# A change to a kernel

A Trainium2 kernel in raw Bass. Each change is traced through the code before it is run; then its result is given, and at the end why.

## The inputs

The reference program's inputs, by name, type and shape:

~~~text
x: float32 [4, 256, 256]
ctx_2048: float32 [4, 512, 256]
mask_Bx1xSxS2_ff0: float32 [4, 1, 256, 512]
mask_BxS2_bf1: bool [4, 512]
mask_BxS2_ik0: int32 [4, 512]
L0_xattn_ln1_scale: float32 [256]
L0_xattn_ln1_offset: float32 [256]
L0_xattn_wq1: float32 [256, 2048]
L0_xattn_bq1: float32 [2048]
L0_xattn_wk1: float32 [256, 2048]
L0_xattn_bk1: float32 [2048]
L0_xattn_wv1: float32 [256, 2048]
L0_xattn_bv1: float32 [2048]
L0_xattn_wo1: float32 [2048, 256]
L0_xattn_bo1: float32 [256]
L0_xattn_bias_k1: float32 [1, 1, 16, 128]
L0_xattn_bias_v1: float32 [1, 1, 16, 128]
L0_xattn_ln2_scale: float32 [256]
L0_xattn_ln2_offset: float32 [256]
L0_xattn_wq2: float32 [256, 2048]
L0_xattn_bq2: float32 [2048]
L0_xattn_wk2: float32 [256, 2048]
L0_xattn_bk2: float32 [2048]
L0_xattn_wv2: float32 [256, 2048]
L0_xattn_bv2: float32 [2048]
L0_xattn_wo2: float32 [2048, 256]
L0_xattn_bo2: float32 [256]
L0_xattn_bias_k2: float32 [1, 1, 16, 128]
L0_xattn_bias_v2: float32 [1, 1, 16, 128]
L0_xattn_ln_mlp_scale: float32 [256]
L0_xattn_ln_mlp_offset: float32 [256]
L0_xattn_w_fc1: float32 [256, 1024]
L0_xattn_b_fc1: float32 [1024]
L0_xattn_w_fc2: float32 [1024, 256]
L0_xattn_b_fc2: float32 [256]
L1_xattn_Wq: float32 [256, 256]
L1_xattn_bq: float32 [256]
L1_xattn_Wk: float32 [256, 64]
L1_xattn_bk: float32 [64]
L1_xattn_Wv: float32 [256, 64]
L1_xattn_bv: float32 [64]
L1_xattn_Wo: float32 [256, 256]
L1_xattn_bo: float32 [256]
L1_xattn_gamma: float32 [256]
L1_xattn_beta: float32 [256]
L2_xattn_Wq: float32 [256, 256]
L2_xattn_Wk: float32 [256, 256]
L2_xattn_Wv: float32 [256, 256]
L2_xattn_Wo: float32 [256, 256]
L2_xattn_ln_gamma: float32 [256]
L2_xattn_ln_beta: float32 [256]
L2_xattn_gate: float32 [1]
L3_xattn_q_w: float32 [256, 256]
L3_xattn_q_b: float32 [256]
L3_xattn_kv_w: float32 [256, 512]
L3_xattn_kv_b: float32 [512]
L3_xattn_out_w: float32 [256, 256]
L3_xattn_out_b: float32 [256]
L3_xattn_postnorm_w: float32 [256]
L3_xattn_mlp_w1: float32 [256, 1024]
L3_xattn_mlp_b1: float32 [1024]
L3_xattn_mlp_w2: float32 [1024, 256]
L3_xattn_mlp_b2: float32 [256]
~~~

## The kernel

This version passes the check below. Parts that the changes do not touch are left out, as marked.

~~~python
import numpy as np
import concourse.bass as bass
from concourse import mybir
from contextlib import ExitStack
FP32 = mybir.dt.float32
FP32R = mybir.dt.float32r
INT32 = mybir.dt.int32
UINT8 = mybir.dt.uint8
ALU = mybir.AluOpType
ACT = mybir.ActivationFunctionType
AX = mybir.AxisListType
P = 128
B, Q, S, D = 4, 256, 512, 256
# ... lines 14 to 17 left out
QT = Q // P
ST = S // P
# ... lines 20 to 45 left out
def semaphores(nc, ctx, prefix=""):
# ... lines 47 to 50 left out
    def make(name):
        taken.append(nc.alloc_semaphore(prefix + name))
# ... lines 53 to 56 left out
    def __init__(self, nc, ctx):
        sb = lambda n, s, d=FP32: ctx.enter_context(nc.sbuf_tensor(n, s, d))
        self.ident = sb("ident", [P, P])
        self.xs = sb("xs", [P, XT, D])
        self.ctx_hi = sb("ctx_hi", [P, KD, C], FP32R)
        self.ctx_lo = sb("ctx_lo", [P, KD, C], FP32R)
        self.bank = [ctx.enter_context(nc.psum_tensor(f"bank{i}", [P, 2, 512], FP32)) for i in range(4)]
    def one(self, n):
        return self.bank[n // 2][:, n % 2, :]
# ... lines 66 to 68 left out
        sem = semaphores(nc, ctx)
        ctok = ctx.enter_context(nc.sbuf_tensor("ctok", [P, CT, D], FP32))
        ident_ready, x_loaded, turned, high_ready, low_ready = map(
            sem, ("ident_ready", "x_loaded", "ctx_turned", "ctx_high_ready", "ctx_low_ready"))
# ... lines 73 to 112 left out
class Steps:
    def __init__(self, per, ahead=0):
        self.per, self.ahead = per, ahead
    def after(self, i, n):
        return i * self.per + (self.ahead + n + 1)
# ... lines 118 to 128 left out
def attention0(nc, sh, packs, ln_cols, u_init, wq_dram, lk_dram, bq_lk_dram, passes=2, pairs=NP0):
# ... lines 130 to 132 left out
    n_mix = {x: n for n, x in enumerate(MIXES0)}
# ... lines 134 to 138 left out
    TILE = Steps(N0)
    DEN = Steps(2 * N0)
    TILE1 = Steps(N0, N0)
    with ExitStack() as ctx:
        sb = lambda n, s, d=FP32: ctx.enter_context(nc.sbuf_tensor(n, s, d))
        sem = semaphores(nc, ctx)
# ... lines 145 to 167 left out
        NPB = 4
        neg_max, total, learned_e, denom = (sb(n, [P, NPB]) for n in ("neg_max", "total", "learned_e", "denom"))
        probs = sb("probs", [P, NPB, S])
# ... lines 171 to 185 left out
        s_bank = lambda g: sh.one(g % 3)
# ... lines 187 to 304 left out
        def _(pe):
            def chunk(it, x):
# ... lines 307 to 322 left out
                else:
                    for j in range(2):
                        at = b * S + (2 * int(kind[1]) + j) * P
# ... lines 326 to 329 left out
            def mix(it, x):
                kind, b = x
                n = n_mix[x]
                pe.wait_ge(mix_ready, MX.after(it, n - 1))
                out = m_bank
                if kind == "u":
                    pe.wait_ge(learned_ready, it + 1)
                    pe.wait_ge(raw_o_loaded, (it + 1) * 16)
                    for hh in range(2):
                        last = pe.matmul(out[0:H0 + 1, 0:D], learned[:, hh, :],
                                         raw[:, (6 + hh) * D:(7 + hh) * D], start=hh == 0, stop=hh == 1)
                elif kind == "mix":
                    u, b = b, b // 2
                    hh = u % 2
                    pe.wait_ge(pt_ready, TILE1.after(it, 2 * u + 1))
                    pe.wait_ge(chunk_ready, CH1.after(it, n_chunk["v1", b]))
                    for s in range(ST):
                        last = mm3(pe, out[:, 0:Q], v_hi[:, b % 2, s, hh * P:(hh + 1) * P], v_lo[:, b % 2, s, hh * P:(hh + 1) * P],
                                   pt_hi[:, u % 2, s, :], pt_lo[:, u % 2, s, :], s == 0, s == ST - 1)
                else:
                    pe.wait_ge(o_split, it + 1)
                    pe.wait_ge(mix_ready, MX.after(it, n_mix["mix", 2 * b + 1]))
                    for qt in range(QT):
                        for hh in range(2):
                            last = mm3(pe, out[:, qt * D:(qt + 1) * D],
                                       o_hi[:, hh, qt * P:(qt + 1) * P], o_lo[:, hh, qt * P:(qt + 1) * P],
                                       w_hi[:, 6 + hh, :], w_lo[:, 6 + hh, :], hh == 0, hh == 1)
                last.then_inc(mix_done, 1)
            def scores(it, g):
                b, hh, qt = g // 4, g // 2 % 2, g % 2
                if g % 2 == 0:
                    pe.wait_ge(chunk_ready, CH1.after(it, n_chunk[f"k{hh}", b]))
                pe.wait_ge(exp_ready, TILE1.after(it, tile_before(g)))
                mm3(pe, s_bank(g), q_hi[:, b % 2, hh, qt * P:(qt + 1) * P], q_lo[:, b % 2, hh, qt * P:(qt + 1) * P],
                    k_hi[:, b % 2, hh, :], k_lo[:, b % 2, hh, :], True, True).then_inc(scores_ready, 1)
            def turn(it, g):
                pe.wait_ge(probs_ready, TILE.after(it, g))
                pe.wait_ge(pt_ready, TILE1.after(it, g - 2))
                for s in range(ST):
                    last = pe.transpose(t_bank(g)[:, s * P:(s + 1) * P], probs[:, g % NPB, s * P:(s + 1) * P], sh.ident[:])
                last.then_inc(turned, 1)
# ... lines 371 to 434 left out
        def _(act):
            def high(it, x):
# ... lines 437 to 441 left out
                if kind == "q":
                    for hh in range(2):
                        last = act.activation(q_hi[:, b % 2, hh, :], out[:, hh * Q:(hh + 1) * Q], ACT.Identity,
                                              bias=cols[:, hh:hh + 1])
# ... lines 446 to 456 left out
            def exp(it, g):
                act.wait_ge(max_ready, TILE1.after(it, g))
                act.wait_ge(turned, TILE1.after(it, g - NPB))
                act.wait_ge(learned_copied, TILE1.after(it, g - NPB))
                at = slice(g % NPB, g % NPB + 1)
                act.activation(probs[:, g % NPB, :], s_bank(g), ACT.Exp, bias=neg_max[:, at], scale=SC0,
                               accum_out=total[:, at]).then_inc(exp_ready, 1)
                b, hh, qt = g // 4, g // 2 % 2, g % 2
                act.activation(learned_e[:, at], lk_pair[:, b * QT + qt, hh:hh + 1], ACT.Exp, bias=neg_max[:, at],
                               scale=-1.0).then_inc(learned_e_ready, 1)
# ... lines 467 to 493 left out
            with act.Fori(0, passes) as a:
# ... lines 495 to 497 left out
                for k in range(KD):
                    act.wait_ge(h_turned, a * KD + k + 1)
                    act.activation(h_full[:, k, :].rearrange("p (h n) -> p h n", h=2), sh.bank[k][:], ACT.Identity,
                                   scale=lncol[:, 0, k:k + 1], bias=lncol[:, 1, k:k + 1]).then_inc(h_scaled, 1)
# ... lines 502 to 505 left out
                act.activation(lk_logit_t[:].rearrange("p (h n) -> p h n", h=2), sh.bank[0][0:H0], ACT.Identity,
                               bias=lk_bias[:], scale=-SC0).then_inc(lk_scaled, 1)
# ... lines 508 to 520 left out
        def _(dve):
# ... lines 522 to 553 left out
            def tile_max(it, g):
                b, hh, qt = g // 4, g // 2 % 2, g % 2
                if g == 0:
                    dve.wait_ge(pair_logit_ready, it + 1)
                dve.wait_ge(learned_e_ready, TILE1.after(it, g - NPB))
                dve.wait_ge(scores_ready, TILE.after(it, g))
                dve.wait_ge(max_ready, TILE1.after(it, g - 2))
                dve.nop().then_inc(waits_taken_dve, 1)
                dve.tensor_tensor_reduce(out=junk[:, g % 2, :], in0=s_bank(g), in1=zeros[:].broadcast_to([P, S]),
                                         scale=-SC0, scalar=lk_pair[:, b * QT + qt, hh:hh + 1],
                                         op0=ALU.add, op1=ALU.min,
                                         accum_out=neg_max[:, g % NPB:g % NPB + 1]).then_inc(max_ready, 1)
            def inverse_sum(it, g):
                dve.wait_ge(learned_e_ready, TILE1.after(it, g))
                dve.wait_ge(learned_copied, TILE1.after(it, g - NPB))
                at = slice(g % NPB, g % NPB + 1)
                dve.tensor_tensor(denom[:, at], total[:, at], learned_e[:, at], ALU.add).then_inc(denom_steps, 1)
                dve.wait_ge(denom_steps, DEN.after(it, 2 * g))
                dve.reciprocal(denom[:, at], denom[:, at]).then_inc(denom_steps, 1)
            def pt_low_part(it, g):
                u = g // 2
                dve.wait_ge(pt_high, TILE.after(it, g))
                part = slice(g % 2 * P, (g % 2 + 1) * P)
                dve.tensor_tensor(pt_lo[:, u % 2, :, part], t_bank(g).rearrange("p (s q) -> p s q", s=ST),
                                  pt_hi[:, u % 2, :, part].bitcast(FP32), ALU.subtract).then_inc(pt_ready, 1)
# ... lines 579 to 601 left out
            dve.nop().then_inc(chunk_ready, NC)
            dve.nop().then_inc(mix_ready, NM)
            dve.nop().then_inc(pt_ready, N0)
            dve.nop().then_inc(max_ready, N0)
            dve.nop().then_inc(xs_final, 1)
            dve.wait_ge(ones_ready, 2)
            with dve.Fori(0, passes) as a:
# ... lines 609 to 612 left out
                dve.nop().then_inc(waits_taken_dve, 1)
# ... lines 614 to 619 left out
                for t in range(XT):
                    dve.tensor_scalar(xn[:, t, :], sh.xs[:, t, :], mv[:, t, 0:1], rstd[:, t:t + 1],
                                      ALU.subtract, ALU.mult).then_inc(xn_ready, 1)
# ... lines 623 to 630 left out
                for n, x in enumerate(EARLY0):
                    low(a * pairs, x)
                    if n == 0:
                        dve.wait_ge(wq_all_loaded, (a + 1) * 48)
                        dve.nop().then_inc(waits_taken_dve, 1)
                    for k, h in products[n::len(EARLY0)]:
                        part = slice(h * HD0, (h + 1) * HD0)
                        dve.tensor_tensor_reduce(out=wq_all[:, k, part], in0=wq_all[:, k, part], in1=lk_rows[:, part],
                                                 scale=1.0, scalar=0.0, op0=ALU.mult, op1=ALU.add,
                                                 accum_out=wq_lk[:, k, h:h + 1])
                dve.tensor_tensor_reduce(out=bq_lk[:, 0, :], in0=bq_lk[:, 0, :], in1=bq_lk[:, 1, :],
                                         scale=-SC0, scalar=0.0, op0=ALU.mult, op1=ALU.add,
                                         accum_out=lk_bias[:]).then_inc(wq_lk_steps, 1)
                round_of(a * pairs, first=True)
                with dve.Fori(1, pairs - 1) as hp:
# ... lines 646 to 648 left out
                    low_mixed(a * pairs + (pairs - 1), x)
                for n in range(4):
                    dve.wait_ge(lp_out, a * 4 + n + 1)
# ... lines 652 to 658 stand in the diff
        self.KF = kv_heads * hd
        self.KK = -(-self.KF // P)
        self.KP = min(self.KF, P)
        self.W = 2 * D + 2 * self.KF
        self.GT = 8 * self.UQ
# ... lines 664 to 708 stand in the diff
    src_hi, src_lo = k_src
    with ExitStack() as ctx:
        sb = lambda n, s, d=FP32: ctx.enter_context(nc.sbuf_tensor(L.name + n, s, d))
        sem = semaphores(nc, ctx, L.name)
# ... lines 713 to 721 left out
        k_part = [sb(f"k_{n}", [P, L.KK, SK], FP32R) for n in ("hi", "lo")]
        q_stack = [sb(f"q_stack{i}", [ROWS, 4, Q], FP32R) for i in range(2)]
        k_stack = [sb(f"k_stack{i}", [ROWS, KH, SK], FP32R) for i in range(2)]
        values = sb("values", [P, KT, L.KVH, 32])
        pt = sb("pt", [P, 2, 4, KT, P])
        probs = sb("probs", [P, L.NPB, SK])
        if key_mask:
# ... lines 729 to 734 left out
        neg_max = sb("neg_max", [P, L.NPB])
        av_sb = sb("av_sb", [P, P])
        inv = sb("inv", [P, 4])
        attn, result = (w_raw[:, i, 0:QT * D].rearrange("p (t d) -> p t d", t=QT) for i in range(2))
        attn_hi, attn_lo = sb("attn_hi", [P, KD, Q], FP32R), sb("attn_lo", [P, KD, Q], FP32R)
        q_rows = nc.dram_tensor(L.name + "_q_rows", (B, 2, D, Q), FP32).ap()
# ... lines 741 to 768 stand in the diff
            def load_src(b):
                sp.dma_start(x_b[:], sh.xs[:, bass.ds(b * QT, QT), :]).then_inc(x_loaded, 16)
                for s_to, s_from in zip(src, (src_hi, src_lo)):
# ... lines 772 to 780 left out
            def store_keys(b, kk):
                sp.wait_ge(chunk_used, L.chunk_count(b - 1, ("k", (kk, L.parts - 1))))
# ... lines 783 to 785 left out
            def query_stack(b, qd):
                if qd == 0:
                    sp.wait_ge(queries_stored, (b + 1) * 32)
                for r in range(3):
                    sp.dma_start(q_stack[qd % 2][r * HD:(r + 1) * HD, :, :].bitcast(FP32),
                                 q_rows[bass.ds(b, 1), int(r == 2), qd * 4 * HD:(qd + 1) * 4 * HD, :]
                                 .rearrange("o (h d) q -> d (o h) q", d=HD)).then_inc(stack_loaded[qd % 2], 16)
            def key_stack(b, qd):
# ... lines 794 to 797 left out
                for r in range(3):
                    sp.dma_start(k_stack[qd % 2][r * HD:(r + 1) * HD, :, :].bitcast(FP32),
                                 k_rows[bass.ds(b, 1), int(r == 1), qd * KH * HD:(qd + 1) * KH * HD, :]
                                 .rearrange("o (h d) q -> d (o h) q", d=HD)).then_inc(stack_loaded[qd % 2], 16)
                if key_mask:
                    sp.dma_start(k_stack[qd % 2][ROWS - 1:ROWS, :, 0:S].bitcast(FP32),
                                 mask_row[:, bass.ds(b, 1), :].broadcast_to([1, KH, S])).then_inc(stack_loaded[qd % 2], 16)
            def round_of(b, last=False):
                for qd in range(1, UQ + 1):
                    if qd == UQ and last:
                        break
                    sp.wait_ge(scores_ready, SCORE.after(b, (qd - 1) * 8 - 1))
                    sp.nop().then_inc(waits_taken_sp, 1)
# ... lines 811 to 844 left out
        def _(pool):
# ... lines 846 to 849 left out
            if key_mask:
                for i in range(2):
                    pool.memset(q_stack[i][ROWS - 1:ROWS, :, :].bitcast(FP32), 1.0).then_inc(setup_done, 1)
            else:
                pool.nop().then_inc(setup_done, 2)
# ... lines 855 to 857 left out
            pool.memset(values[:, :, :, HD:HD + 1], 1.0).then_inc(setup_done, 1)
            pool.wait_ge(setup_done, STACKS_SET + 2)
            if key_mask:
# ... lines 861 to 866 stand in the diff
                kind, c = x
                c_bank = bank_of(x, start)
                if not start:
                    pe.wait_ge(chunk_used, L.chunk_count(it, x) - 1)
                if kind == "x":
                    pe.wait_ge(x_loaded, (it + 2) * 16)
                    for k in range(KD):
                        for t in range(QT):
                            last = pe.transpose(c_bank[:, k * Q + t * P:k * Q + (t + 1) * P],
                                                x_b[:, t, k * P:(k + 1) * P], sh.ident[:])
                elif kind == "q":
                    pe.wait_ge(w_split, 4)
                    pe.wait_ge(chunk_used, L.chunk_count(it, ("x", 0)))
                    for half in range(KD):
                        for k in range(KD):
                            at = slice(half * P, (half + 1) * P)
                            last = mm3(pe, c_bank[:, half * Q:(half + 1) * Q], w_hi[:, k, at], w_lo[:, k, at],
                                       src[0][:, k, S:S + Q], src[1][:, k, S:S + Q], k == 0, k == KD - 1)
                elif kind == "k":
                    kk, part = c
                    pe.wait_ge(src_loaded, (it + 2) * 32)
                    at = slice(D + kk * P, D + kk * P + L.KP)
                    keys = slice(part * PW, (part + 1) * PW)
                    for k in range(KD):
                        last = mm3(pe, c_bank[0:L.KP, 0:PW], w_hi[:, k, at], w_lo[:, k, at],
                                   src[0][:, k, keys], src[1][:, k, keys], k == 0, k == KD - 1)
                else:
                    at = slice(D + L.KF, D + 2 * L.KF)
                    for t in range(L.VC):
                        keys = slice((c * L.VC + t) * P, (c * L.VC + t + 1) * P)
                        for k in range(KD):
                            last = mm3(pe, c_bank[:, t * L.KF:(t + 1) * L.KF], src[0][:, k, keys], src[1][:, k, keys],
                                       w_hi[:, k, at], w_lo[:, k, at], k == 0, k == KD - 1)
                last.then_inc(chunk_done, 1)
            def scores(it, g):
                qd, qt, h = g // 8, g // 4 % 2, g % 4
                if g % 8 == 0:
                    pe.wait_ge(stack_loaded[qd % 2], stack_count(it, qd))
                pe.wait_ge(max_ready, TILE.after(it, g - L.NSB))
                for c in range(L.parts):
                    last = pe.matmul(s_bank(g)[:, c, :], q_stack[qd % 2][:, h, qt * P:(qt + 1) * P],
# ... lines 908 to 927 stand in the diff
                            head = (j // 2) * KH + h % KH
                            last = pe.matmul(m_bank[h * 32:(h + 1) * 32, 0:P], values[:, s, head, :],
                                             pt[:, j % 2, h, s, :], start=s == 0, stop=s == KT - 1)
                elif kind == "back":
                    last = pe.transpose(m_bank[:, 0:P], av_sb[:], sh.ident[:])
                elif kind == "turn":
                    for k in range(KD):
                        for t in range(QT):
                            last = pe.transpose(m_bank[:, k * Q + t * P:k * Q + (t + 1) * P],
                                                attn[:, t, k * P:(k + 1) * P], sh.ident[:])
                else:
                    at = slice(D + 2 * L.KF, 2 * D + 2 * L.KF)
                    for t in range(QT):
                        for k in range(KD):
                            last = mm3(pe, m_bank[:, t * D:(t + 1) * D],
                                       attn_hi[:, k, t * P:(t + 1) * P], attn_lo[:, k, t * P:(t + 1) * P],
# ... lines 944 to 963 stand in the diff
                chunk(-1, x, start=True)
            pe.wait_ge(chunk_used, len(L.early))
            for g in range(L.ahead):
                scores(0, g)
            round_of(0, first=True)
# ... lines 969 to 976 stand in the diff
                kind, c = x
                c_bank = bank_of(x, start)
                act.wait_ge(chunk_done, L.chunk_count(it, x))
                if kind == "x":
                    act.activation(src[0][:, :, S:S + Q], c_bank.rearrange("p (k q) -> p k q", k=KD), ACT.Copy)\
                       .then_inc(chunk_high, 1)
                elif kind == "q":
                    act.wait_ge(cols_ready, 1)
                    for half in range(KD):
                        last = act.activation(q_full[:, half, :], c_bank[:, half * Q:(half + 1) * Q], ACT.Identity,
                                              bias=cols[:, half:half + 1], scale=L.scale)
                    last.then_inc(chunk_high, 1)
                elif kind == "k":
                    kk, part = c
                    if not start:
                        act.wait_ge(keys_stored[kk], (it + 1) * 32)
                    act.activation(k_part[0][0:L.KP, kk, part * PW:(part + 1) * PW], c_bank[0:L.KP, 0:PW],
# ... lines 994 to 1014 stand in the diff
                    act.wait_ge(mix_done, MIX.after(it, L.n_mix[x]))
                    act.activation(av_sb[:], m_bank[:, 0:P], ACT.Copy).then_inc(mix_used, 1)
                elif kind == "turn":
# ... lines 1018 to 1038 stand in the diff
                act.dma_start(gate[:], gate_dram.partition_broadcast(P)).then_inc(small_loaded, 16)
            act.wait_ge(weights_loaded, 16)
            for k in range(KD):
                for n in range(2):
                    part = slice(n * (L.W // 2), (n + 1) * (L.W // 2))
                    act.activation(w_hi[:, k, part], w_raw[:, k, part], ACT.Copy).then_inc(w_high, 1)
            if L is L2:
                act.wait_ge(small_loaded, NSM * 16)
# ... lines 1047 to 1060 stand in the diff
                kind, c = x
                n = L.chunk_count(it, x)
                c_bank = bank_of(x, start)
                dve.wait_ge(chunk_high, n)
                if kind == "x":
                    dve.tensor_tensor(src[1][:, :, S:S + Q], c_bank.rearrange("p (k q) -> p k q", k=KD),
                                      src[0][:, :, S:S + Q].bitcast(FP32), ALU.subtract).then_inc(chunk_used, 1)
                elif kind == "q":
# ... lines 1069 to 1072 left out
                    dve.tensor_tensor(q_part[1][:], q_full[:], q_part[0][:].bitcast(FP32), ALU.subtract).then_inc(chunk_used, 1)
                elif kind == "k":
                    kk, part = c
                    keys = slice(part * PW, (part + 1) * PW)
                    dve.scalar_tensor_tensor(k_part[1][0:L.KP, kk, keys], c_bank[0:L.KP, 0:PW], cols[0:L.KP, 2 + kk:3 + kk],
                                             k_part[0][0:L.KP, kk, keys].bitcast(FP32), ALU.add, ALU.subtract)\
                       .then_inc(chunk_used, 1)
                else:
                    for t in range(L.VC):
                        last = dve.tensor_tensor(
                            values[:, c * L.VC + t, :, 0:HD],
                            c_bank[:, t * L.KF:(t + 1) * L.KF].rearrange("p (h d) -> p h d", d=HD),
                            rows[:, 0:L.KF].rearrange("p (h d) -> p h d", d=HD), ALU.add)
# ... lines 1086 to 1107 stand in the diff
                if kind == "back":
                    dve.wait_ge(mix_done, n)
                    by_head = m_bank[:, 0:P].rearrange("p (h d) -> p h d", h=4)
                    dve.reciprocal(inv[:], by_head[:, :, HD]).then_inc(inv_ready, 1)
                    dve.wait_ge(inv_ready, it * halves + j + 1)
                    at = (j // 2) * 4 * HD
                    dve.tensor_tensor(attn[:, j % 2, at:at + 4 * HD].rearrange("p (h d) -> p h d", h=4), by_head[:, :, 0:HD],
                                      inv[:].rearrange("p (h o) -> p h o", o=1).broadcast_to([P, 4, HD]), ALU.mult)\
                       .then_inc(mix_used, 1)
                elif kind == "turn":
                    dve.wait_ge(attn_high, it + 1)
                    dve.tensor_tensor(attn_lo[:], m_bank.rearrange("p (k q) -> p k q", k=KD), attn_hi[:].bitcast(FP32),
                                      ALU.subtract).then_inc(mix_used, 1)
                elif kind == "out":
                    dve.wait_ge(mix_done, n)
                    for t in range(QT):
                        last = dve.scalar_tensor_tensor(result[:, t, :], m_bank[:, t * D:(t + 1) * D], gate[:],
                                                        rows[:, L.KF:L.KF + D], ALU.mult, ALU.add)
                    last.then_inc(mix_used, 1)
                    dve.wait_ge(mix_used, USED.after(it, L.n_mix[x]))
                    at = bass.ds(it * QT, QT)
                    dve.tensor_tensor(dest[:, at, :], result, sh.xs[:, at, :], ALU.add).then_inc(result_ready, 1)
            def next_mask(it):
                dve.wait_ge(mask_loaded, (it + 1) * 16)
                dve.wait_ge(max_ready, TILE.after(it, -1))
# ... lines 1133 to 1155 stand in the diff
                    dve.wait_ge(w_high, 2 * k + n + 1)
                    part = slice(n * (L.W // 2), (n + 1) * (L.W // 2))
                    dve.tensor_tensor(w_lo[:, k, part], w_raw[:, k, part], w_hi[:, k, part].bitcast(FP32), ALU.subtract)\
                       .then_inc(w_split, 1)
            dve.wait_ge(small_loaded, NSM * 16)
            if L is not L2:
                dve.memset(gate[:], 1.0).then_inc(gate_ready, 1)
            dve.wait_ge(gate_ready, 1)
            dve.tensor_scalar(cols[:, 0:2], cols[:, 0:2], L.scale, None, ALU.mult).then_inc(cols_ready, 1)
            for x in L.early:
                chunk(-1, x, start=True)
                if x[0] == "x" and key_mask:
                    dve.wait_ge(mask_loaded, 16)
                    dve.tensor_scalar(mask_bias[:], mask_raw[:], 0.0, -MASKED, ALU.is_equal, ALU.mult).then_inc(mask_row_steps, 1)
# ... lines 1170 to 1183 stand in the diff
    for i, t in enumerate(tiles):
        dve.wait_ge(stats_done, i + 1)
        dve.bn_aggr(mv[:, t, :], stats[:, t, :]).then_inc(mv_ready, 1)
def norm_stream_and_context(nc, sh, rows_dram, ctx_dram, cols_dram, out_hi, out_lo):
    CT = C // P
    with ExitStack() as ctx:
        sb = lambda n, s, d=FP32: ctx.enter_context(nc.sbuf_tensor("n2" + n, s, d))
        sem = semaphores(nc, ctx, "n2")
# ... lines 1192 to 1194 left out
        (rows_loaded, x_stats_done, x_mv_ready, x_var_ready, x_root_ready, x_rstd_steps, x_normed, x_scaled_pool,
         x_scaled_dve) = map(sem, ("rows_loaded x_stats_done x_mv_ready x_var_ready x_root_ready x_rstd_steps x_normed "
                                   "x_scaled_pool x_scaled_dve").split())
# ... lines 1198 to 1202 left out
        cols_loaded, stats_done, mv_ready, var_ready, root_ready, rstd_steps, normed, turned, scaled, high, split = map(
            sem, "cols_loaded stats_done mv_ready var_ready root_ready rstd_steps normed turned scaled high split".split())
        ctx_loaded = [sem(f"ctx_loaded{b}") for b in range(B)]
# ... lines 1206 to 1214 left out
        def _(pe):
            for n in range(B * KD):
# ... lines 1217 to 1221 left out
                last.then_inc(turned, 1)
        @block.scalar
        def _(act):
            act.wait_ge(x_var_ready, 1)
            act.activation(x_root[:], x_var[:], ACT.Sqrt).then_inc(x_root_ready, 1)
            for b in range(B):
                at = slice(b * ST, (b + 1) * ST)
                act.wait_ge(var_ready, b + 1)
                act.activation(root[:, at], var[:, at], ACT.Sqrt).then_inc(root_ready, 1)
            act.wait_ge(cols_loaded, 16)
            for n in range(B * KD):
                act.wait_ge(turned, n + 1)
                if n >= 2:
                    act.wait_ge(split, n - 1)
                k = n % KD
                act.activation(full[:, n % 2, :], sh.one(n), ACT.Identity, scale=cols[:, 0, k:k + 1],
                               bias=cols[:, 1, k:k + 1]).then_inc(scaled, 1)
        @block.gpsimd
        def _(pool):
# ... lines 1241 to 1246 left out
            for n in range(B * KD):
                b, k = n // KD, n % KD
                pool.wait_ge(high, n + 1)
                pool.tensor_tensor(out_lo[:, k, b * S:(b + 1) * S], full[:, n % 2, :],
                                   out_hi[:, k, b * S:(b + 1) * S].bitcast(FP32), ALU.subtract).then_inc(split, 1)
        @block.vector
        def _(dve):
# ... lines 1254 to 1258 left out
            for t in range(XT):
                dve.tensor_scalar(sh.xs[:, t, :], sh.xs[:, t, :], x_mv[:, t, 0:1], x_rstd[:, t:t + 1],
                                  ALU.subtract, ALU.mult).then_inc(x_normed, 1)
            for b in range(B):
# ... lines 1263 to 1268 left out
                at = slice(b * ST, (b + 1) * ST)
                dve.wait_ge(mv_ready, (b + 1) * ST)
                dve.tensor_scalar(var[:, at], mv[:, at, 1], 1e-5, None, ALU.add).then_inc(var_ready, 1)
            for b in range(B):
                at = slice(b * ST, (b + 1) * ST)
# ... lines 1274 to 1290 left out
FT = FF // P
def mlp(nc, sh, name, tokens, gelu, rms, eps, w1_dram, w2_dram, cols_dram, b2_dram, out_dram=None):
    HT = T // 2
    with ExitStack() as ctx:
        sb = lambda n, s, d=FP32: ctx.enter_context(nc.sbuf_tensor(name + n, s, d))
        sem = semaphores(nc, ctx, name)
# ... lines 1297 to 1327 left out
        parts = [[w1[j][:, i // 2, i % 2 * 512:(i % 2 + 1) * 512] for i in range(4)] +
# ... lines 1329 to 1371 left out
        def _(act):
# ... lines 1373 to 1378 left out
            for n in range(4):
# ... lines 1380 to 1383 left out
                act.activation(h_full[:, n % 2, :], sh.one(n), ACT.Identity, scale=cols[:, FT + k:FT + k + 1],
                               bias=cols[:, FT + KD + k:FT + KD + k + 1]).then_inc(scaled, 1)
# ... lines 1386 to 1395 left out
        def _(dve):
# ... lines 1397 to 1415 left out
            for n in range(4):
                half, k = n // 2, n % 2
                to = [h[j][:, k, half * HT:(half + 1) * HT] for j in range(2)]
# ... lines 1419 to 1440 left out
def layer0_packs(get):
    packs = np.zeros((2 * NP0 + 1, P, PACK_W), np.float32)
    for a in range(2):
        w = {n: get(f"w{n}{a + 1}") for n in "qkvo"}
        small = [get(f"bq{a + 1}"), get(f"bk{a + 1}"), get(f"bias_v{a + 1}").reshape(-1), get(f"bv{a + 1}")]
        for hp in range(NP0):
            to, heads = packs[a * NP0 + hp], slice(hp * 2 * HD0, (hp + 1) * 2 * HD0)
# ... lines 1448 to 1474 left out
def layouts(get):
    l0 = lambda n: get("L0_xattn_" + n)
    l1 = lambda n: get("L1_xattn_" + n)
    l2 = lambda n: get("L2_xattn_" + n)
    l3 = lambda n: get("L3_xattn_" + n)
# ... lines 1480 to 1499 left out
def build(nc, ins, out):
    with ExitStack() as ctx:
        sh = Shared(nc, ctx)
# ... lines 1503 to 1507 left out
        with ExitStack() as of_layer2:
            normed = [of_layer2.enter_context(nc.sbuf_tensor(f"normed_{n}", [P, KD, C], FP32R)) for n in ("hi", "lo")]
# ... lines 1510 to 1528 left out
~~~

## The check

Each version is built for the chip and then run in the instruction-level simulator with its race detector on. The run must end, and the outputs must be finite and agree with the reference within bounds. A version can fail by a data race, a semaphore race, a deadlock, NaN or inf, wrong values, a read of memory that it has not written, or a refusal by the build. The simulator fills memory that was never written with NaN and refuses most reads of bytes that still belong to an earlier tile. The race detector takes semaphore waits and drains, with what follows from them, as order. Queue order serves between TensorE's matmuls and transposes, except in the row-tile case below; on another engine it does not order a compute instruction's write after an earlier compute instruction's read, whatever the distance. It also counts as data races, when nothing orders them, two engines on one PSUM bank and 32-partition quadrant, reads included; two matmuls from different row tiles of one tiling mode into one bank and quadrant; and two Pool instructions in which different Q7 cores both read or both write the same 16 partitions, the cores being counted from each operand's start partition. A wait on an engine's compute instruction covers its earlier compute instructions. Most reads of SBUF or PSUM bytes last written under another tensor's name are refused, padding included.

## Change 1, to the kernel above

~~~diff
--- before.py
+++ after.py
@@ -652,7 +652,7 @@
                     dve.tensor_tensor(sh.xs[:, 2 * n:2 * n + 2, :], sh.one(4 + n).rearrange("p (t d) -> p t d", t=2),
                                       sh.xs[:, 2 * n:2 * n + 2, :], ALU.add).then_inc(xs_final, 1)
 class Small:
-    def __init__(self, name, heads, hd, kv_heads, keys, scale, mix_from, early_from, early_step):
+    def __init__(self, name, heads, hd, kv_heads, keys, scale, values_at, early_from, early_step):
         self.name, self.NH, self.HD, self.KVH, self.SK, self.scale = name, heads, hd, kv_heads, keys, scale
         self.UQ = heads // 4
         self.KH = 4 * kv_heads // heads
@@ -664,45 +664,47 @@
         self.KT = keys // P
         self.parts = 1 if keys <= 512 else 2
         self.PW = keys // self.parts
-        self.NSB = 4 // self.parts
-        self.ahead, self.max_ahead, self.exp_ahead = self.NSB, self.NSB, max(1, self.NSB - 1)
-        self.NPB = 8 // self.parts
+        self.NSB = 2 // self.parts
+        self.E = 2 // self.parts
+        self.NS = self.GT // self.E
+        self.ahead = 4 if self.parts == 1 else 3
+        self.NPB = 8 if self.parts == 1 else 5
         VC = {32: 4, 16: 2}[heads]
         self.VC = VC
         self.v_chunks = [("v", c) for c in range(self.KT // VC)]
         self.early = [("x", 0), ("q", 0)] + [("k", (kk, c)) for kk in range(self.KK) for c in range(self.parts)]
         self.chunk_at = {}
         for i, x in enumerate(self.v_chunks):
-            self.chunk_at.setdefault((3 if self.KT == 4 else 1) + i, []).append(x)
+            self.chunk_at.setdefault(values_at + i, []).append(x)
         for i, x in enumerate(self.early):
             self.chunk_at.setdefault(early_from + early_step * i, []).append(x)
         self.mixes = [(kind, j) for j in range(2 * self.UQ) for kind in ("av", "back")] + [("turn", 0), ("out", 0)]
         self.n_mix = {x: n for n, x in enumerate(self.mixes)}
-        self.mix_at, self.take_at, self.late_at = {}, {}, {}
         last = 2 * self.UQ - 1
-        for j in range(last):
-            self.mix_at[4 * j + mix_from], self.mix_at[4 * j + 6] = ("av", j), ("back", j)
-            self.take_at[4 * j + mix_from + 1], self.take_at[4 * j + 7] = ("av", j), ("back", j)
-        for i, x in enumerate([("av", last), ("back", last), ("turn", 0), ("out", 0)]):
-            self.late_at[i + mix_from - 4] = x
+        av_step = lambda j: 4 // self.E * j + (4 if self.E == 2 else 6)
+        self.before_turns = {av_step(j): ("av", j) for j in range(last)}
+        self.after_turns = {av_step(j): ("back", j) for j in range(last)}
+        self.late_before = {2: ("av", last), 5 - self.E: ("turn", 0)}
+        self.late_after = {2: ("back", last), 6 - self.E if self.E == 1 else 3: ("out", 0)}
         self.CHUNK = Steps(len(self.v_chunks) + len(self.early), len(self.early))
         chunks = self.v_chunks + self.early
         self.n_chunk = {x: n for n, x in enumerate(chunks)}
         self.stack_dmas = 6 + (heads == 16)
     def chunk_count(self, it, x):
         return self.CHUNK.after(it, self.n_chunk[x])
-L1 = Small("l1", 32, 8, 8, 512, 8.0 ** -0.5, 5, 6, 3)
-L2 = Small("l2", 16, 16, 16, 512, 0.25, 5, 7, 2)
-L3 = Small("l3", 16, 16, 16, 768, 1.0 / 16, 4, 9, 3)
+L1 = Small("l1", 32, 8, 8, 512, 8.0 ** -0.5, 2, 4, 2)
+L2 = Small("l2", 16, 16, 16, 512, 0.25, 2, 5, 1)
+L3 = Small("l3", 16, 16, 16, 768, 1.0 / 16, 2, 9, 3)
 ROWS = 65
 MASKED = 1e30
 def small_attention(nc, sh, L, k_src, weights, cols_dram, rows_dram, mask_dram, gate_dram, dest):
-    HD, UQ, GT, KH, SK, KT, PW = L.HD, L.UQ, L.GT, L.KH, L.SK, L.KT, L.PW
+    HD, UQ, GT, KH, SK, KT, PW, E = L.HD, L.UQ, L.GT, L.KH, L.SK, L.KT, L.PW, L.E
     key_mask = L is not L1
     SCORE = Steps(GT, 1)
     TILE = Steps(GT, 4)
-    TURN = Steps(GT * L.parts, L.NPB * L.parts)
-    PARTS = Steps(GT * L.parts // 2, 1)
+    SHIFT = Steps(GT)
+    TURN = Steps(GT, L.NPB)
+    EXPS = Steps(L.NS, 2)
     MIX = Steps(len(L.mixes), len(L.mixes))
     USED = Steps(len(L.mixes), 1)
     halves = 2 * UQ
@@ -741,28 +743,27 @@
         k_rows = nc.dram_tensor(L.name + "_k_rows", (B, 2, L.KF, SK), FP32).ap()
         names = ("queries_stored keys_stored0 keys_stored1 weights_loaded small_loaded x_loaded src_loaded mask_loaded mask_copied mask_row_steps setup_done "
                  "w_high w_split cols_ready gate_ready chunk_done chunk_high chunk_used q_full_ready q_high "
-                 "scores_ready max_ready exp_ready turned pt_copied_dve pt_copied_act mix_done mix_used "
-                 "attn_high inv_ready result_ready stack_loaded0 stack_loaded1 waits_taken_dve waits_taken_sp")
+                 "scores_ready max_ready shifted turned pt_ready mix_done mix_used "
+                 "attn_high inv_ready result_ready stack_loaded0 stack_loaded1 waits_taken_dve waits_taken_sp waits_taken_pool")
         (queries_stored, keys_stored0, keys_stored1, weights_loaded, small_loaded, x_loaded, src_loaded, mask_loaded, mask_copied, mask_row_steps, setup_done,
          w_high, w_split, cols_ready, gate_ready, chunk_done, chunk_high, chunk_used, q_full_ready, q_high,
-         scores_ready, max_ready, exp_ready, turned, pt_copied_dve, pt_copied_act, mix_done, mix_used,
-         attn_high, inv_ready, result_ready, stack_loaded0, stack_loaded1, waits_taken_dve, waits_taken_sp) = map(sem, names.split())
+         scores_ready, max_ready, shifted, turned, pt_ready, mix_done, mix_used,
+         attn_high, inv_ready, result_ready, stack_loaded0, stack_loaded1, waits_taken_dve, waits_taken_sp, waits_taken_pool) = map(sem, names.split())
         stack_loaded = (stack_loaded0, stack_loaded1)
         keys_stored = (keys_stored0, keys_stored1)
-        pt_copied = (pt_copied_dve, pt_copied_act)
         NSM = 2 + (L is L2)
         STACKS_SET, SETUP = 6, 9
         block = ctx.enter_context(nc.Block())
         if L.parts == 1:
-            s_bank = lambda g: sh.one(g % 4)[:, 0:PW].rearrange("p (c k) -> p c k", c=1)
+            s_bank = lambda g: sh.one(g % 2)[:, 0:PW].rearrange("p (c k) -> p c k", c=1)
         else:
-            s_bank = lambda g: sh.bank[g % 2][:, :, 0:PW]
+            s_bank = lambda g: sh.bank[0][:, :, 0:PW]
+        t_pair = lambda e: sh.bank[1 + e % 2][:, :, 0:PW]
+        TP = PW // P
         m_bank = sh.one(7)
         bank_of = lambda x, start: sh.one(L.early.index(x)) if start else sh.one(6)
-        part_of = lambda g, c: g * L.parts + c
-        TP = PW // P
-        pt_free = lambda it, g: MIX.after(it, L.n_mix["av", g // 4 - 2]) if g >= 8 else \
-            MIX.after(it - 1, L.n_mix["av", g // 4 - 2 + halves])
+        pt_free = lambda it, j: MIX.after(it, L.n_mix["av", j - 2]) if j >= 2 else \
+            MIX.after(it - 1, L.n_mix["av", j - 2 + halves])
         stack_count = lambda it, qd: (it * (UQ // 2) + qd // 2 + 1) * 16 * L.stack_dmas
         @block.sync
         def _(sp):
@@ -861,6 +862,12 @@
                 pool.memset(zeros[:], 0.0).then_inc(setup_done, 1)
             else:
                 pool.nop().then_inc(setup_done, 1)
+            with pool.Fori(0, B) as b:
+                for g in range(GT):
+                    pool.wait_ge(max_ready, TILE.after(b, g))
+                    pool.nop().then_inc(waits_taken_pool, 1)
+                    pool.tensor_scalar(probs[:, g % L.NPB, :], probs[:, g % L.NPB, :],
+                                       neg_max[:, g % L.NPB:g % L.NPB + 1], None, ALU.subtract).then_inc(shifted, 1)
         @block.tensor
         def _(pe):
             def chunk(it, x, start=False):
@@ -908,20 +915,19 @@
                                      k_stack[qd % 2][:, h % KH, c * PW:(c + 1) * PW], start=True, stop=True)
                 last.then_inc(scores_ready, 1)
             def turn(it, g):
-                pe.wait_ge(exp_ready, TILE.after(it, g))
-                for c in range(L.parts):
-                    m = part_of(g, c)
-                    pe.wait_ge(pt_copied[m % 2], PARTS.after(it, m // 2 - 1))
-                    for s in range(TP):
-                        last = pe.transpose(sh.one(4 + m % 2)[:, s * P:(s + 1) * P],
-                                            probs[:, g % L.NPB, (c * TP + s) * P:(c * TP + s + 1) * P], sh.ident[:])
-                    last.then_inc(turned, 1)
+                pe.wait_ge(shifted, SHIFT.after(it, g))
+                if g % E == 0:
+                    pe.wait_ge(pt_ready, EXPS.after(it, g // E - 2))
+                for s in range(KT):
+                    half, at = (g % 2, s) if L.parts == 1 else (s // TP, s % TP)
+                    last = pe.transpose(t_pair(g // E)[:, half, at * P:(at + 1) * P],
+                                        probs[:, g % L.NPB, s * P:(s + 1) * P], sh.ident[:])
+                last.then_inc(turned, 1)
             def mix(it, x):
                 kind, j = x
                 pe.wait_ge(mix_used, USED.after(it, L.n_mix[x] - 1))
                 if kind == "av":
-                    for e in range(2):
-                        pe.wait_ge(pt_copied[e], PARTS.after(it, part_of(4 * j + 3, L.parts - 1) // 2))
+                    pe.wait_ge(pt_ready, EXPS.after(it, (4 * j + 3) // E))
                     pe.wait_ge(chunk_used, L.chunk_count(it, L.v_chunks[-1]))
                     for s in range(KT):
                         for h in range(4):
@@ -944,20 +950,26 @@
                                        w_hi[:, k, at], w_lo[:, k, at], k == 0, k == KD - 1)
                 last.then_inc(mix_done, 1)
             def round_of(it, first=False, last=False):
-                for g in range(GT):
-                    if g + L.ahead < GT:
-                        scores(it, g + L.ahead)
-                    elif not last:
-                        scores(it + 1, g + L.ahead - GT)
-                    for x in L.chunk_at.get(g, []):
+                for e in range(L.NS):
+                    for g in range(e * E + L.ahead, (e + 1) * E + L.ahead):
+                        if g < GT:
+                            scores(it, g)
+                        elif not last:
+                            scores(it + 1, g - GT)
+                    if e in L.late_before and not first:
+                        mix(it - 1, L.late_before[e])
+                    if e in L.before_turns:
+                        mix(it, L.before_turns[e])
+                    for x in L.chunk_at.get(e, []):
                         if x in L.v_chunks or not last:
                             chunk(it, x)
-                    turn(it, g)
-                    if g in L.late_at and not first:
-                        mix(it - 1, L.late_at[g])
-                    if g in L.mix_at:
-                        mix(it, L.mix_at[g])
-            pe.nop().then_inc(turned, L.NPB * L.parts)
+                    for g in range(e * E, (e + 1) * E):
+                        turn(it, g)
+                    if e in L.late_after and not first:
+                        mix(it - 1, L.late_after[e])
+                    if e in L.after_turns:
+                        mix(it, L.after_turns[e])
+            pe.nop().then_inc(turned, L.NPB)
             pe.nop().then_inc(mix_done, len(L.mixes))
             pe.nop().then_inc(scores_ready, 1)
             for x in L.early:
@@ -969,8 +981,8 @@
             with pe.Fori(1, B - 1) as b:
                 round_of(b)
             round_of(B - 1, last=True)
-            for g in sorted(L.late_at):
-                mix(B - 1, L.late_at[g])
+            for x in L.mixes[-4:]:
+                mix(B - 1, x)
         @block.scalar
         def _(act):
             def chunk(it, x, start=False):
@@ -994,21 +1006,13 @@
                                    ACT.Identity, bias=cols[0:L.KP, 2 + kk:3 + kk]).then_inc(chunk_high, 1)
                 else:
                     act.nop().then_inc(chunk_high, 1)
-            def exp(it, g):
-                act.wait_ge(max_ready, TILE.after(it, g))
-                to = probs[:, g % L.NPB, :].rearrange("p (c k) -> p c k", c=L.parts)
-                at = neg_max[:, g % L.NPB:g % L.NPB + 1]
-                act.activation(to, to, ACT.Exp, bias=at,
-                               scale=-1.0).then_inc(exp_ready, 1)
-            def pt_part(it, g):
-                for c in range(L.parts):
-                    m = part_of(g, c)
-                    if m % 2 == 1:
-                        act.wait_ge(turned, TURN.after(it, m))
-                        act.wait_ge(mix_done, pt_free(it, g))
-                        act.activation(pt[:, g // 4 % 2, g % 4, c * TP:(c + 1) * TP, :],
-                                       sh.one(4 + m % 2)[:, 0:PW].rearrange("p (s q) -> p s q", s=TP), ACT.Copy)\
-                           .then_inc(pt_copied_act, 1)
+            def exp(it, e):
+                j, h = e * E // 4, e * E % 4
+                act.wait_ge(turned, TURN.after(it, (e + 1) * E - 1))
+                act.wait_ge(mix_done, pt_free(it, j))
+                to = pt[:, j % 2, h:h + E, :, :].rearrange("p h s q -> p (h s) q")
+                act.activation(to.rearrange("p (c s) q -> p c s q", c=2), t_pair(e).rearrange("p c (s q) -> p c s q", s=TP),
+                               ACT.Exp, scale=-1.0).then_inc(pt_ready, 1)
             def mix(it, x):
                 kind, j = x
                 if kind == "av":
@@ -1018,21 +1022,16 @@
                     act.wait_ge(mix_done, MIX.after(it, L.n_mix[x]))
                     act.activation(attn_hi[:], m_bank.rearrange("p (k q) -> p k q", k=KD), ACT.Copy).then_inc(attn_high, 1)
             def round_of(it, first=False, last=False):
-                for g in range(GT):
-                    if g in L.take_at:
-                        mix(it, L.take_at[g])
-                    if g + L.exp_ahead < GT:
-                        exp(it, g + L.exp_ahead)
-                    elif not last:
-                        exp(it + 1, g + L.exp_ahead - GT)
-                    for x in L.chunk_at.get(g, []):
+                for e in range(L.NS):
+                    if e in L.late_before and not first:
+                        mix(it - 1, L.late_before[e])
+                    if e in L.before_turns:
+                        mix(it, L.before_turns[e])
+                    for x in L.chunk_at.get(e, []):
                         if x in L.v_chunks or not last:
                             chunk(it, x)
-                    pt_part(it, g)
-                    if g in L.late_at and not first:
-                        mix(it - 1, L.late_at[g])
-            act.nop().then_inc(exp_ready, 4)
-            act.nop().then_inc(pt_copied_act, 1)
+                    exp(it, e)
+            act.nop().then_inc(pt_ready, 2)
             act.dma_start(cols[:], cols_dram).then_inc(small_loaded, 16)
             act.dma_start(rows[:], rows_dram.partition_broadcast(P)).then_inc(small_loaded, 16)
             if L is L2:
@@ -1047,14 +1046,12 @@
                 act.activation(gate[:], gate[:], ACT.Tanh).then_inc(gate_ready, 1)
             for x in L.early:
                 chunk(-1, x, start=True)
-            for g in range(L.exp_ahead):
-                exp(0, g)
             round_of(0, first=True)
             with act.Fori(1, B - 1) as b:
                 round_of(b)
             round_of(B - 1, last=True)
-            for g in sorted(L.late_at):
-                mix(B - 1, L.late_at[g])
+            for x in L.mixes[-4:]:
+                mix(B - 1, x)
         @block.vector
         def _(dve):
             def chunk(it, x, start=False):
@@ -1086,22 +1083,13 @@
                     last.then_inc(chunk_used, 1)
             def tile_max(it, g):
                 dve.wait_ge(scores_ready, SCORE.after(it, g))
-                dve.wait_ge(turned, TURN.after(it, part_of(g - L.NPB, L.parts - 1)))
+                dve.wait_ge(turned, TURN.after(it, g - L.NPB))
                 dve.nop().then_inc(waits_taken_dve, 1)
                 qt = g // 4 % 2
                 dve.tensor_tensor_reduce(out=probs[:, g % L.NPB, :].rearrange("p (c k) -> p c k", c=L.parts), in0=s_bank(g),
                                          in1=zeros[:].broadcast_to([P, L.parts, PW]) if key_mask else mask[:, qt:qt + 1, :], scale=-1.0, scalar=3e38,
                                          op0=ALU.add, op1=ALU.min, accum_out=neg_max[:, g % L.NPB:g % L.NPB + 1])\
                    .then_inc(max_ready, 1)
-            def pt_part(it, g):
-                for c in range(L.parts):
-                    m = part_of(g, c)
-                    if m % 2 == 0:
-                        dve.wait_ge(turned, TURN.after(it, m))
-                        dve.wait_ge(mix_done, pt_free(it, g))
-                        dve.tensor_copy(pt[:, g // 4 % 2, g % 4, c * TP:(c + 1) * TP, :],
-                                        sh.one(4 + m % 2)[:, 0:PW].rearrange("p (s q) -> p s q", s=TP))\
-                           .then_inc(pt_copied_dve, 1)
             def mix(it, x):
                 kind, j = x
                 n = MIX.after(it, L.n_mix[x])
@@ -1133,23 +1121,24 @@
                 dve.tensor_copy(mask[:], mask_in[:]).then_inc(mask_copied, 1)
                 dve.wait_ge(mask_copied, it + 1)
             def round_of(it, first=False, last=False):
-                for g in range(GT):
-                    if g + L.max_ahead < GT:
-                        tile_max(it, g + L.max_ahead)
-                    elif not last:
-                        if g + L.max_ahead == GT and not key_mask:
-                            next_mask(it + 1)
-                        tile_max(it + 1, g + L.max_ahead - GT)
-                    for x in L.chunk_at.get(g, []):
+                for e in range(L.NS):
+                    for g in range(e * E + L.ahead, (e + 1) * E + L.ahead):
+                        if g < GT:
+                            tile_max(it, g)
+                        elif not last:
+                            if g == GT and not key_mask:
+                                next_mask(it + 1)
+                            tile_max(it + 1, g - GT)
+                    if e in L.late_before and not first:
+                        mix(it - 1, L.late_before[e])
+                    for x in L.chunk_at.get(e, []):
                         if x in L.v_chunks or not last:
                             chunk(it, x)
-                    pt_part(it, g)
-                    if g in L.late_at and not first:
-                        mix(it - 1, L.late_at[g])
-                    if g in L.take_at:
-                        mix(it, L.take_at[g])
+                    if e in L.late_after and not first:
+                        mix(it - 1, L.late_after[e])
+                    if e in L.after_turns:
+                        mix(it, L.after_turns[e])
             dve.nop().then_inc(max_ready, 4)
-            dve.nop().then_inc(pt_copied_dve, 1)
             dve.nop().then_inc(mix_used, 1)
             for k in range(KD):
                 for n in range(2):
@@ -1170,14 +1159,14 @@
             dve.wait_ge(setup_done, SETUP)
             if not key_mask:
                 next_mask(0)
-            for g in range(L.max_ahead):
+            for g in range(L.ahead):
                 tile_max(0, g)
             round_of(0, first=True)
             with dve.Fori(1, B - 1) as b:
                 round_of(b)
             round_of(B - 1, last=True)
-            for g in sorted(L.late_at):
-                mix(B - 1, L.late_at[g])
+            for x in L.mixes[-4:]:
+                mix(B - 1, x)
 def token_stats(dve, tokens, tiles, stats, mv, stats_done, mv_ready):
     for t in tiles:
         dve.bn_stats(stats[:, t, :], tokens[:, t, :]).then_inc(stats_done, 1)
~~~

### Trace

1. The hunks, in diff order.
 - `Small`: `mix_from` becomes `values_at`; new `E` and `NS`; `NSB` 4//parts becomes 2//parts; `ahead` 4 or 3; `NPB` 8 or 5. Schedules become `before_turns`, `after_turns`, `late_before`, `late_after`, keyed by step e.
 - `small_attention` counters: `SHIFT`, `TURN` per tile, `EXPS` per step with 2 ahead; `PARTS` goes.
 - Semaphores: `exp_ready` and the `pt_copied` pair go; `shifted`, `pt_ready`, `waits_taken_pool` come. Score banks are 0 and 1; `t_pair` uses `sh.bank[1]` and `sh.bank[2]`.
 - Pool: new loop subtracting `neg_max` from `probs` in place.
 - PE: `turn` fills a pair, the av wait changes, `round_of` runs over e, and the tail is `L.mixes[-4:]`.
 - ACT: `exp` now reads the transposed pair and writes `pt`; `pt_part` goes.
 - DVE: `tile_max` wait is per tile, `pt_part` goes, and `round_of` and the tail change.

2. Sizes. L1: UQ = 8, GT = 64, E = 2, NS = 32, NPB = 8, KT = 4, one v chunk at e = 2, early chunks at 4, 6, 8. L2: UQ = 4, GT = 32, E = 2, NS = 16, v chunks at 2, 3, early at 5 to 8. L3: parts = 2, PW = 384, E = 1, NS = 32, NPB = 5, v chunks at 2, 3, 4, early at 9 to 24. All chunk keys lie inside `range(L.NS)`.

3. Do all mixes land inside the round? `av_step = lambda j: 4 // self.E * j + (4 if self.E == 2 else 6)`, for j in `range(last)`. L3: 4j + 6, last = 7, so j = 6 gives 30 < 32, inside. L1: 2j + 4, last = 15, so j = 0 gives 4, j = 13 gives 30, and j = 14 gives 32. The loop is `for e in range(L.NS)`, that is 0 to 31. L2: last = 7, j = 6 gives 16 against steps 0 to 15. So in L1 ("av", 14) and ("back", 14), and in L2 ("av", 6) and ("back", 6), have keys that are never visited.

4. Does some other place emit them? `late_before` has ("av", last) at 2 and ("turn", 0) at 3; `late_after` has ("back", last) at 2 and ("out", 0) at 3. The tail is `L.mixes[-4:]`: av 15, back 15, turn, out. None of these is av 14 or back 14. The same dictionaries drive PE, ACT and DVE, so all three omit the pair.

5. Consequence in L1 counts. `mixes` has 34 entries, so MIX = Steps(34, 34) and USED = Steps(34, 1). Round 0 on PE emits av and back for j = 0..13: 28 increments, so `mix_done` reaches 34 + 28 = 62 and `mix_used` 1 + 28 = 29.
 ACT round 1, e = 0: `exp(1, 0)` waits `mix_done` for `pt_free(1, 0)` = MIX.after(0, n_mix["av", 14]) = 34 + 28 + 1 = 63. PE would next raise it in `mix(0, ("av", 15))` at e = 2 of round 1, whose first wait is `mix_used` >= USED.after(0, 29) = 31. `mix_used` is 29 and only mixes raise it. PE cannot pass. The value 63 never arrives and ACT stays as well.
 PE may stop even sooner: `turn(1, 4)`, at step 2, needs `pt_ready` for step 0, but the late mix precedes that turn, so its wait of 31 is what holds PE.

6. Can round 0 reach that point, or does something fail before? Startup: PE issues scores 0..3; scores 2 needs `max_ready` TILE.after(0, 0) = 5, which DVE's first `tile_max` gives from seed 4. `tile_max` waits `turned` TURN.after(0, g - 8) = g + 1, at most 4 against seed 8. It moves.
 Steady state at e = 10: PE scores 24 and 25 need maxima 22 and 23, issued by DVE in step 9. DVE's `tile_max` 24 needs turn 16, issued at PE step 8. No cycle there.

7. Pool access: does the in-place shift race? `pool.wait_ge(max_ready, TILE.after(b, g))` orders it after DVE's write of `probs` and `neg_max`. PE's `turn` waits `shifted` it*64 + g + 1. DVE reuses slot g % 8 only after `turned` for g - 8, which follows the shift. Operands are SBUF with one partition start, legal for Pool. The arithmetic holds: `probs` is -s, minus -max gives max - s, and Exp with scale -1 gives exp(s - max).

8. Transposed pairs: `turn` waits at g % 2 == 0 for `pt_ready` EXPS.after(0, e - 2), which is 1 at e = 0 against seed 2. `exp` waits `turned` for tile 2e + 1, so ACT reads the pair after both halves, while PE writes the other `t_pair`. Banks 2 to 5 are disjoint from score banks 0 and 1, chunk bank 6 and mix bank 7. The PSUM rule on bank and quadrant in the Trainium skill page "PSUM — Partial Sum Buffer" is met.
 Could the startup chunk banks clash? PE waits `chunk_used` for `len(L.early)` before its first score.

9. `pt` slots: `exp` for j = 2 (e = 4) waits for av 0. PE issues av 0 at step 4 before its turns, waiting `pt_ready` for step 1, which ACT has already issued. ACT's `mix` av comes before its `exp` in the same step, and PE's av before its turns, so these agree. Shape: `pt[:, j % 2, h:h + 2]` holds 2 x 4 x 128 elements, split as c = 2, s = 4, matching the pair.
 `values`: av 0 waits `chunk_used` for the v chunk of step 2. DVE's rewrite in the next round is ordered by `chunk_done`, which follows the late av on PE.

10. SP's store and stack order is partly left out (lines 811 to 844), so its position against the new chunk steps cannot be checked. It cannot raise `mix_used`, whose printed increments are all in the mixes, so it cannot cure step 5.

11. Ranking. Round 0 of L1 shows no race or unwritten read in the printed lines. Round 1 of L1 stops on every schedule: `mix_used` is held at 29 where PE needs 31, and `mix_done` at 62 where ACT needs 63. L2 has the same omission but is not reached. The forecast is that the run hangs or is reported as a deadlock, before wrong values could be compared.

Verdict before the run: it deadlocks (chance of passing: 3 in 100).

### Result

The version deadlocked.

~~~text
DeadlockException: Deadlock detected!
simulate(): machine quiescent with 10 timeline(s) still parked — deadlock:
  Core 0: ACT waits for PE, PE waits for ACT.
  The program has branches, so an instruction said to be still to come may never run.
  Core 0: ACT is stuck at I-9906 (Activation, kernel.py:1014): l1mix_done (Sem125) is 62 and must be >= 63. PE I-7752 (Matmult, kernel.py:935) would add 1, but comes 17 instructions after I-19893, where PE is stuck; 67 more instructions would add to it.
  Core 0: PE is stuck at I-19893 (FusedRegOps, just before kernel.py:935): l1mix_used (Sem126) is 29 and must be >= 31. ACT I-9915 (Activation, kernel.py:1020) would add 1, but comes 5 instructions after I-9906, where ACT is stuck; 67 more instructions would add to it.
  Core 0: DVE is stuck at I-10714 (TensorTensor, kernel.py:1079): l1chunk_high (Sem116) is 7 and must be >= 8. ACT I-9921 (EventSemaphore, just before kernel.py:1014) would add 1, but comes 7 instructions after I-9906, where ACT is stuck; 4 more instructions would add to it.
  Core 0: SP is stuck at I-19857 (FusedRegOps, just before kernel.py
~~~

## Trying a fix

Steps 3 to 5 found it: `l1mix_done` 62 against 63 on ACT, `l1mix_used` 29 against 31 on PE. `av_step` must stay below `NS`, also for L2. A second round-edge slip: L3's `NPB` 5 does not divide 32, so next tile 0 overwrites unturned tile 30.

~~~diff
--- before.py
+++ after.py
@@ -669,5 +669,5 @@
         self.NS = self.GT // self.E
         self.ahead = 4 if self.parts == 1 else 3
-        self.NPB = 8 if self.parts == 1 else 5
+        self.NPB = 8 if self.parts == 1 else 4
         VC = {32: 4, 16: 2}[heads]
         self.VC = VC
@@ -682,5 +682,5 @@
         self.n_mix = {x: n for n, x in enumerate(self.mixes)}
         last = 2 * self.UQ - 1
-        av_step = lambda j: 4 // self.E * j + (4 if self.E == 2 else 6)
+        av_step = lambda j: min(4 // self.E * j + (4 if self.E == 2 else 6), self.NS - 1)
         self.before_turns = {av_step(j): ("av", j) for j in range(last)}
         self.after_turns = {av_step(j): ("back", j) for j in range(last)}
~~~

L1's pair 14 moves to step 31 and L2's pair 6 to step 15, after the previous pair and with `pt_ready` for steps 29 and 13 already due; the last-four tail stays right. With four L3 slots, `tile_max` e + 3 waits for turn e - 1, which PE reaches without needing that maximum, and 4 divides 32. The risk is SP's left-out order against the new chunk steps in L2 and L3; round 0 of L1 passed it, so a pass is likely. Chance of passing: 80 in 100.

The patched version passed the check.

The run confirms that the two lines together let all three layers finish, though not on a chip. Neither was run alone, so the need for the `NPB` hunk rests on the code. The `min` cures the gap and keeps the last-four tail; step 0 of the next round, through the late dictionaries and a longer tail, would be another place. L3 gives up its fifth `probs` slot: `tile_max` now waits for the turn of g - 4.

## Why change 1 failed

Two rules matter here, and both come from the code. The first decides the deadlock; the second concerns the fault in L3 that the failed run did not show. A wait on a count needs every increment that it assumes, so every mix of a round must be emitted in that round or carried to the next. Before the change the largest keys of `take_at`, 4j + 7 at j = `last` - 1, were 63 in L1 and 31 in L2 and L3, each one below `GT`.

The second rule concerns slots. `tile_max` waits by tile distance, g - `NPB`, while the slot is g % `NPB` and g restarts each round. The two agree across the edge only when `NPB` divides `GT`. Before the change `NPB` was 8 for L1 and L2 and 4 for L3, which divide 64 and 32.

A chip would hang on the first fault too, since the hangs page of the Trainium skill names unsatisfiable semaphore waits as a usual cause.

The trace in hindsight. The forecast was right, by the real cause. Steps 3 and 5 decided it, and both hold.

L2's j = 6 at key 16 had the same gap, which the failed run did not reach; the patched version puts that pair at step 15. Step 10 says that all printed increments of `mix_used` are in the mixes. It leaves out the seed of `dve.nop().then_inc(mix_used, 1)`, which step 5 counts, so its conclusion stands.

The trace missed a fault in L3. With `NPB` = 5 and `GT` = 32, `tile_max(1, 0)` waits for the turn of tile 27, while slot 0 last held tile 30. Step 7 tested only g % 8. The patched version uses 4 slots and passed, but no run had 5 slots with the deadlock cured, so this fault is read from the code.

To carry over. When a per-step schedule is rebuilt as dictionaries keyed by step, check for each configuration that the largest key lies inside the loop, that every item is emitted once per round or carried to the next, and that the tail emits whatever was carried. Check also that each wait before a slot is reused covers the tile that the slot last held. Where the wait goes by tile distance and the slot index restarts each round, the number of slots must divide the tiles of a round.
